# Stage lag between the two interleaved chains of the fast-weight phase

A Trainium2 kernel in raw Bass, reviewed for correctness before it was run.

## The reference

~~~python
import numpy as np
import jax
import jax.numpy as jnp
def _softmax(x, axis=-1):
    return jax.nn.softmax(x, axis=axis)
def _gelu(x):
    return jax.nn.gelu(x, approximate=True)
def _silu(x):
    return jax.nn.silu(x)
def _sigmoid(x):
    return jax.nn.sigmoid(x)
def _layernorm(x, axis=-1, eps=1e-05):
    m = jnp.mean(x, axis=axis, keepdims=True)
    v = jnp.var(x, axis=axis, keepdims=True)
    return (x - m) / jnp.sqrt(v + eps)
def _scatter_add(tgt, idx, src, axis=0):
    return tgt.at[idx].add(src)
def _segment_sum(src, seg, n):
    return jax.ops.segment_sum(src, seg, n)
kernel_name = 'mk_adaln_d1_jaxref_r8_2598e1'
def setup_inputs(seed: int=0):
    np.random.seed(seed)
    _w = jnp.asarray
    def _L0_attn_setup():
        import jax, jax.numpy as jnp
        import numpy as np
        B, L, DIM = (2, 512, 256)
        HEAD_DIM = 128
        H = DIM // HEAD_DIM
        CHUNK = 64
        NS_STEPS = 2
        BASE_LR_INV = float(np.log(np.expm1(0.01)))
        def silu(x):
            return x * jax.nn.sigmoid(x)
        def silu_backprop(dy, x):
            s = jax.nn.sigmoid(x)
            return dy * s * (1.0 + x * (1.0 - s))
        def newtonschulz5(G, steps=NS_STEPS):
            a, b, c = (3.4445, -4.775, 2.0315)
            X = G.astype(jnp.bfloat16)
            X = X / (jnp.linalg.norm(X, axis=(1, 2), keepdims=True) + 1e-07)
            for _ in range(steps):
                A = X @ X.transpose(0, 2, 1)
                Bm = b * A + c * (A @ A)
                X = a * X + Bm @ X
            return X
        key = jax.random.key(seed)
        ks = jax.random.split(key, 8)
        gain = np.sqrt(2.0)
        x = jax.random.normal(ks[0], (B, L, DIM), jnp.float32)
        w0 = jax.random.normal(ks[1], (H, HEAD_DIM, HEAD_DIM), jnp.float32) * (gain / np.sqrt(HEAD_DIM))
        w1 = jax.random.normal(ks[2], (H, HEAD_DIM, HEAD_DIM), jnp.float32) * (gain / np.sqrt(HEAD_DIM))
        w2 = jax.random.normal(ks[3], (H, HEAD_DIM, HEAD_DIM), jnp.float32) * (gain / np.sqrt(HEAD_DIM))
        W_qkv = jax.random.normal(ks[4], (DIM, 3 * DIM), jnp.float32) / np.sqrt(DIM)
        W_lr = jax.random.normal(ks[5], (DIM, 3 * H), jnp.float32) / np.sqrt(DIM)
        b_lr = jnp.zeros((3 * H,), jnp.float32)
        W_proj = jax.random.normal(ks[6], (DIM, DIM), jnp.float32) / np.sqrt(DIM)
        onorm_w = jnp.ones((HEAD_DIM,), jnp.float32)
        return {'x': x, 'w0': w0, 'w1': w1, 'w2': w2, 'W_qkv': W_qkv, 'W_lr': W_lr, 'b_lr': b_lr, 'W_proj': W_proj, 'onorm_w': onorm_w}
    _L0_attn_in = _L0_attn_setup()
    def _L0_ffn_setup():
        import jax, jax.numpy as jnp
        import numpy as np
        TOP_K = 6
        CAP_FACTOR = 2
        def _shared_swiglu(x, wg, wu, wd):
            return jax.nn.silu(x @ wg.T) * (x @ wu.T) @ wd.T
        key = jax.random.key(seed)
        ks = jax.random.split(key, 8)
        B, S, D, E, F, FS = (4, 256, 256, 64, 176, 352)
        scale = jnp.float32(0.02)
        return {'hidden_states': jax.random.normal(ks[0], (B, S, D), jnp.float32), 'gate_w': jax.random.normal(ks[1], (E, D), jnp.float32) * scale, 'w_gate': jax.random.normal(ks[2], (E, F, D), jnp.float32) * scale, 'w_up': jax.random.normal(ks[3], (E, F, D), jnp.float32) * scale, 'w_down': jax.random.normal(ks[4], (E, D, F), jnp.float32) * scale, 'sh_gate': jax.random.normal(ks[5], (FS, D), jnp.float32) * scale, 'sh_up': jax.random.normal(ks[6], (FS, D), jnp.float32) * scale, 'sh_down': jax.random.normal(ks[7], (D, FS), jnp.float32) * scale}
    _L0_ffn_in = _L0_ffn_setup()
    _L0_c = _w((lambda *s: np.random.randn(*s).astype(np.float32) * 0.05)(16, 256))
    _L0_wmod = _w((lambda *s: np.random.randn(*s).astype(np.float32) * 0.05)(256, 6 * 256) * 256 ** (-0.5))
    _d = {'L0_attn_x': _L0_attn_in['x'], 'L0_attn_w0': _L0_attn_in['w0'], 'L0_attn_w1': _L0_attn_in['w1'], 'L0_attn_w2': _L0_attn_in['w2'], 'L0_attn_W_qkv': _L0_attn_in['W_qkv'], 'L0_attn_W_lr': _L0_attn_in['W_lr'], 'L0_attn_b_lr': _L0_attn_in['b_lr'], 'L0_attn_W_proj': _L0_attn_in['W_proj'], 'L0_attn_onorm_w': _L0_attn_in['onorm_w'], 'L0_ffn_gate_w': _L0_ffn_in['gate_w'], 'L0_ffn_w_gate': _L0_ffn_in['w_gate'], 'L0_ffn_w_up': _L0_ffn_in['w_up'], 'L0_ffn_w_down': _L0_ffn_in['w_down'], 'L0_ffn_sh_gate': _L0_ffn_in['sh_gate'], 'L0_ffn_sh_up': _L0_ffn_in['sh_up'], 'L0_ffn_sh_down': _L0_ffn_in['sh_down'], 'L0_c': _L0_c, 'L0_wmod': _L0_wmod}
    _x0 = _d['L0_attn_x']
    _d['L0_attn_x'] = jax.random.normal(jax.random.fold_in(jax.random.key(seed), 1), (16, 256, 256), dtype=_x0.dtype)
    del _x0
    return _d
def reference(L0_attn_x, L0_attn_w0, L0_attn_w1, L0_attn_w2, L0_attn_W_qkv, L0_attn_W_lr, L0_attn_b_lr, L0_attn_W_proj, L0_attn_onorm_w, L0_ffn_gate_w, L0_ffn_w_gate, L0_ffn_w_up, L0_ffn_w_down, L0_ffn_sh_gate, L0_ffn_sh_up, L0_ffn_sh_down, L0_c, L0_wmod):
    def _L0_attn_ref(x, w0, w1, w2, W_qkv, W_lr, b_lr, W_proj, onorm_w):
        import jax, jax.numpy as jnp
        import numpy as np
        B, L, DIM = (2, 512, 256)
        HEAD_DIM = 128
        H = DIM // HEAD_DIM
        CHUNK = 64
        NS_STEPS = 2
        BASE_LR_INV = float(np.log(np.expm1(0.01)))
        def silu(x):
            return x * jax.nn.sigmoid(x)
        def silu_backprop(dy, x):
            s = jax.nn.sigmoid(x)
            return dy * s * (1.0 + x * (1.0 - s))
        def newtonschulz5(G, steps=NS_STEPS):
            a, b, c = (3.4445, -4.775, 2.0315)
            X = G.astype(jnp.bfloat16)
            X = X / (jnp.linalg.norm(X, axis=(1, 2), keepdims=True) + 1e-07)
            for _ in range(steps):
                A = X @ X.transpose(0, 2, 1)
                Bm = b * A + c * (A @ A)
                X = a * X + Bm @ X
            return X
        b, l, d = x.shape
        bh = b * H
        qkv = silu(x @ W_qkv)
        qkv = qkv.reshape(b, l, 3, H, HEAD_DIM).transpose(2, 0, 3, 1, 4).reshape(3, bh, l, HEAD_DIM)
        q, k, v = (qkv[0], qkv[1], qkv[2])
        q = q / (jnp.linalg.norm(q, axis=2, keepdims=True) + 1e-05)
        k = k / (jnp.linalg.norm(k, axis=2, keepdims=True) + 1e-05)
        lr = jax.nn.softplus(x @ W_lr + b_lr + BASE_LR_INV)
        lr = lr.reshape(b, l, 3, H, 1).transpose(2, 0, 3, 1, 4).reshape(3, bh, l, 1)
        lr0, lr1, lr2 = (lr[0], lr[1], lr[2])
        w0b = jnp.tile(w0, (b, 1, 1))
        w1b = jnp.tile(w1, (b, 1, 1))
        w2b = jnp.tile(w2, (b, 1, 1))
        w0n = jnp.linalg.norm(jax.lax.stop_gradient(w0b), axis=1, keepdims=True)
        w1n = jnp.linalg.norm(jax.lax.stop_gradient(w1b), axis=1, keepdims=True)
        w2n = jnp.linalg.norm(jax.lax.stop_gradient(w2b), axis=1, keepdims=True)
        nC = l // CHUNK
        def resh(t):
            return t.reshape(bh, nC, CHUNK, t.shape[-1]).transpose(1, 0, 2, 3)
        qc, kc, vc, l0c, l1c, l2c = map(resh, (q, k, v, lr0, lr1, lr2))
        def step(carry, inp):
            w0_, w1_, w2_ = carry
            qi, ki, vi, lr0i, lr1i, lr2i = inp
            gate = ki @ w0_
            hb = ki @ w2_
            sg = silu(gate)
            hidden = sg * hb
            dhidden = vi @ w1_.transpose(0, 2, 1)
            dhbm = dhidden * sg
            dgate = dhidden * hb
            dgba = silu_backprop(dgate, gate)
            w1g = newtonschulz5(jnp.einsum('bch,bcd->bhd', hidden * lr1i, vi))
            w0g = newtonschulz5(jnp.einsum('bcd,bch->bdh', ki * lr0i, dgba))
            w2g = newtonschulz5(jnp.einsum('bcd,bch->bdh', ki * lr2i, dhbm))
            w1_ = w1_ + w1g
            w0_ = w0_ + w0g
            w2_ = w2_ + w2g
            w0_ = w0_ / (jnp.linalg.norm(w0_, axis=1, keepdims=True) + 1e-05) * w0n
            w1_ = w1_ / (jnp.linalg.norm(w1_, axis=1, keepdims=True) + 1e-05) * w1n
            w2_ = w2_ / (jnp.linalg.norm(w2_, axis=1, keepdims=True) + 1e-05) * w2n
            oi = silu(qi @ w0_) * (qi @ w2_) @ w1_
            return ((w0_, w1_, w2_), oi)
        (_, _, _), out = jax.lax.scan(step, (w0b, w1b, w2b), (qc, kc, vc, l0c, l1c, l2c))
        out = out.transpose(1, 0, 2, 3).reshape(bh, l, HEAD_DIM)
        out = out * jax.lax.rsqrt(jnp.mean(out * out, axis=-1, keepdims=True) + 1e-05) * onorm_w
        out = out.reshape(b, H, l, HEAD_DIM).transpose(0, 2, 1, 3).reshape(b, l, d)
        return out @ W_proj
    def _L0_ffn_ref(hidden_states, gate_w, w_gate, w_up, w_down, sh_gate, sh_up, sh_down):
        import jax, jax.numpy as jnp
        import numpy as np
        TOP_K = 6
        CAP_FACTOR = 2
        def _shared_swiglu(x, wg, wu, wd):
            return jax.nn.silu(x @ wg.T) * (x @ wu.T) @ wd.T
        B, S, D = hidden_states.shape
        E = gate_w.shape[0]
        x = hidden_states.reshape(-1, D)
        N = x.shape[0]
        A = N * TOP_K
        C = CAP_FACTOR * ((A + E - 1) // E)
        scores = jax.nn.softmax(x @ gate_w.T, axis=-1)
        topk_w, topk_idx = jax.lax.top_k(scores, TOP_K)
        topk_w = topk_w / (topk_w.sum(-1, keepdims=True) + 1e-20)
        flat_e = topk_idx.reshape(-1)
        flat_w = topk_w.reshape(-1)
        order = jnp.argsort(flat_e)
        se = flat_e[order]
        st = order // TOP_K
        sw = flat_w[order]
        counts = jnp.bincount(flat_e, length=E)
        offsets = jnp.cumsum(counts) - counts
        pos = jnp.arange(A) - offsets[se]
        valid = pos < C
        pos_c = jnp.minimum(pos, C - 1)
        buf = jnp.zeros((E, C, D), x.dtype).at[se, pos_c].add(jnp.where(valid[:, None], x[st], jnp.zeros((), x.dtype)))
        g = jnp.einsum('ecd,efd->ecf', buf, w_gate)
        u = jnp.einsum('ecd,efd->ecf', buf, w_up)
        eo = jnp.einsum('ecf,edf->ecd', jax.nn.silu(g) * u, w_down)
        gathered = eo[se, pos_c] * (sw * valid.astype(sw.dtype))[:, None]
        y = jnp.zeros_like(x).at[st].add(gathered).reshape(B, S, D)
        return y + _shared_swiglu(hidden_states, sh_gate, sh_up, sh_down)
    x = L0_attn_x
    mod = (_silu(L0_c) @ L0_wmod).reshape(L0_c.shape[0], 6, 1, -1)
    sa, ca, ga, sb, cb, gb = (mod[:, 0], mod[:, 1], mod[:, 2], mod[:, 3], mod[:, 4], mod[:, 5])
    ga = (2 * (ga >= 0) - 1) * jnp.maximum(jnp.abs(ga), 0.25)
    gb = (2 * (gb >= 0) - 1) * jnp.maximum(jnp.abs(gb), 0.25)
    h = _layernorm(x, axis=-1) * (1 + ca) + sa
    x = x + ga * _L0_attn_ref(h, L0_attn_w0, L0_attn_w1, L0_attn_w2, L0_attn_W_qkv, L0_attn_W_lr, L0_attn_b_lr, L0_attn_W_proj, L0_attn_onorm_w)
    h = _layernorm(x, axis=-1) * (1 + cb) + sb
    x = x + gb * _L0_ffn_ref(h, L0_ffn_gate_w, L0_ffn_w_gate, L0_ffn_w_up, L0_ffn_w_down, L0_ffn_sh_gate, L0_ffn_sh_up, L0_ffn_sh_down)
    return x
_drawn_inputs = setup_inputs
def setup_inputs(seed=0):
    import zlib
    import numpy as np
    out = dict(_drawn_inputs(seed))
    spreads = {'L0_attn_b_lr': (0.0, 0.8), 'L0_attn_onorm_w': (1.0, 0.2)}
    factors = {'L0_ffn_gate_w': 8.0,
     'L0_ffn_w_gate': 8.0,
     'L0_ffn_w_up': 8.0,
     'L0_ffn_w_down': 8.0,
     'L0_ffn_sh_gate': 8.0,
     'L0_ffn_sh_up': 8.0,
     'L0_ffn_sh_down': 8.0}
    for name, (base, spread) in spreads.items():
        noise = np.random.default_rng([zlib.crc32(name.encode()), seed]).standard_normal(out[name].shape)
        drawn = base * np.exp(spread * noise) if base else spread * noise
        out[name] = jnp.asarray(drawn.astype(out[name].dtype))
    for name, factor in factors.items():
        out[name] = (out[name] * factor).astype(out[name].dtype)
    return out
~~~

## The kernel before

This version passed the check below.

Parts that the change does not touch are left out, as marked.

~~~python
from contextlib import ExitStack
import numpy as np
import concourse.bass as bass
from concourse import mybir
F32 = mybir.dt.float32
BF16 = mybir.dt.bfloat16
I32 = mybir.dt.int32
ACT = mybir.ActivationFunctionType
ALU = mybir.AluOpType
AX_X = mybir.AxisListType.X
P = 128
B, L, D = 16, 256, 256
H, HD = 2, 128
KD = D // P
N = B * L
UPB = L // P
NLR = 3 * H
CH = 64
NC = L // CH
BG = 4
NG = B // BG
E, TOPK = 64, 6
F, FS = 176, 352
CAP = 2 * ((N * TOPK + E - 1) // E)
CT = CAP // P
TT = N // P
NT = -(-((N * TOPK + E * (P - 1)) // P) // P) * P
WRING = 8
TILES_AHEAD = 8
ACT_SET = "sigmoid_and_others"
BASE_LR_INV = float(np.log(np.expm1(0.01)))
NS_A, NS_B, NS_C = 3.4375, -4.78125, 2.03125
BIG = float(1 << 17)
class PhaseSems:
# ... lines 35 to 38 left out
    def take(self, name):
        self.taken.append(self.nc.alloc_semaphore(name))
# ... lines 41 to 60 left out
def phase_modulation(nc, T):
    with ExitStack() as ctx:
        sems = ctx.enter_context(PhaseSems(nc))
        def sb(name, shape, dt=F32):
            return ctx.enter_context(nc.sbuf_tensor("m_" + name, shape, dt))
# ... lines 66 to 73 left out
        psM = ctx.enter_context(nc.psum_tensor("psM", [P, 3, 512], F32))
# ... lines 75 to 120 left out
def phase_qkv(nc, T):
    with ExitStack() as ctx:
        sems = ctx.enter_context(PhaseSems(nc))
        def sb(name, shape, dt=F32):
            return ctx.enter_context(nc.sbuf_tensor("q_" + name, shape, dt))
        def ps(name, shape, dt=F32):
            return ctx.enter_context(nc.psum_tensor("q_" + name, shape, dt))
# ... lines 128 to 165 left out
        h1 = sig("h1", 1)
        hd = sig("h", 1)
        hps = sig("hps", 1, ahead=True)
        hTd = sig("hT", 1, ahead=True)
        qps = sig("qps", 2, ahead=True)
        exd = sig("ex", 2)
        yd = sig("y", 2, ahead=True)
        zd = sig("z", 2, ahead=True)
        sqd = sig("sq", 2)
        ssd = sig("ss", 2, ahead=True)
        nrd = sig("nrm", 2)
        n1 = sig("n1", 2)
        n2 = sig("n2", 2)
        qkd = sig("qk", 2)
        tps = sig("tps", 2, ahead=True)
        tTd = sig("tT", 2, ahead=True)
        out = sig("out", 6, 16)
        freed = sig("freed", 1, ahead=True)
        block = ctx.enter_context(nc.Block())
        xv = T["x"].rearrange("b (u p) d -> b p u d", p=P)
        @block.sync
        def _(sp):
            def load(b):
                sp.dma_start(x[:, :, :], xv[bass.ds(b, 1), :, :, :].rearrange("b p u d -> (b p) u d")).then_inc(x_in.sem, 16)
                for j, dst in ((1, scale1), (0, shift)):
                    src = T["mod"][bass.ds(b, 1), j, :].broadcast_to([P, D])
                    sp.dma_start(dst[:, :], src).then_inc(x_in.sem, 16)
            load(0)
            sp.dma_start(wqkv[:, :, :], T["wqkv"].rearrange("(k p) n -> p k n", p=P)).then_inc(wload, 16)
            sp.dma_start(wlr[:, :, :], T["wlr"].rearrange("(k p) n -> p k n", p=P)).then_inc(wload, 16)
            sp.dma_start(blr[:, :], T["blr"].rearrange("(a n) -> a n", a=1).broadcast_to([P, NLR])).then_inc(wload, 16)
            freed.prefill(sp)
            with sp.Fori(0, B) as it:
                sp.wait_ge(xnd.sem, xnd.at(it, 2))
                sp.sem_inc(carrier, 1)
                sp.wait_ge(hd.sem, hd.at(it, 1))
                sp.sem_inc(carrier, 1)
                load((it + 1) % B)
                for u in range(UPB):
                    row = it * L + u * P
                    sp.wait_ge(qkd.sem, qkd.at(it, u + 1))
                    sp.dma_start(T["kv"][bass.ds(row, P), :], y[:, u, D:3 * D]).then_inc(out.sem, 16)
                    sp.wait_ge(zd.sem, zd.at(it, u + 1))
                    sp.dma_start(T["zlr"][bass.ds(row, P), :], zl[:, u, :]).then_inc(out.sem, 16)
                    sp.wait_ge(tTd.sem, tTd.at(it, u + 1))
                    sp.sem_inc(carrier, 1)
                    sp.dma_start(T["qkvT"][:, :, bass.ds(row, P)].rearrange("j d t -> d j t"),
                                 tT[:, u, :, :]).then_inc(out.sem, 16)
                sp.wait_ge(out.sem, out.at(it, 6))
                sp.sem_inc(freed.sem, 1)
            sp.wait_ge(x_in.sem, x_in.at(B, 3))
        @block.gpsimd
        def _(pool):
            make_identity(nc, pool, ident[:, :], id_done)
            pool.memset(half[:, :], 0.5).then_inc(consts, 1)
            pool.memset(mhalf[:, :], -0.5).then_inc(consts, 1)
            pool.memset(eps[:, :], 1e-5).then_inc(consts, 1)
            pool.wait_ge(consts, 3)
            with pool.Fori(0, B) as it:
                pool.wait_ge(ag.sem, ag.at(it, 2))
                pool.tensor_tensor(rstd[:, :], aggr[:, :, 1], eps[:, 0:UPB], ALU.add).then_inc(lv.sem, 1)
                pool.wait_ge(lv.sem, lv.at(it, 1))
                pool.tensor_tensor(rstd[:, :], rstd[:, :], mhalf[:, 0:UPB], ALU.pow).then_inc(rs.sem, 1)
                pool.wait_ge(xnd.sem, xnd.at(it, 2))
                pool.wait_ge(x_in.sem, x_in.at(it, 3))
                pool.tensor_tensor(xn[:, :, :], xn[:, :, :], scale1[:, :].unsqueeze(1).broadcast_to([P, UPB, D]),
                                   ALU.mult).then_inc(h1.sem, 1)
                pool.wait_ge(h1.sem, h1.at(it, 1))
                pool.wait_ge(hps.sem, hps.before(it, 1))
                pool.tensor_tensor(hm[:, :, :], xn[:, :, :], shift[:, :].unsqueeze(1).broadcast_to([P, UPB, D]),
                                   ALU.add).then_inc(hd.sem, 1)
                for u in range(UPB):
                    pool.wait_ge(yd.sem, yd.at(it, u + 1))
                    pool.wait_ge(ssd.sem, ssd.before(it, u + 1))
                    pool.tensor_tensor(sq[:, u, :], y[:, u, 0:2 * D], y[:, u, 0:2 * D], ALU.mult).then_inc(sqd.sem, 1)
                for u in range(UPB):
                    pool.wait_ge(ssd.sem, ssd.at(it, u + 1))
                    pool.tensor_tensor(nrm[:, u, :], ssum[:, u, :], half[:, 0:4], ALU.pow).then_inc(nrd.sem, 1)
        @block.tensor
        def _(pe):
            hps.prefill(pe)
            qps.prefill(pe)
            tps.prefill(pe)
            pe.wait_ge(id_done, 2)
            pe.wait_ge(wload, 48)
            with pe.Fori(0, B) as it:
                pe.wait_ge(hd.sem, hd.at(it, 1))
                pe.wait_ge(hTd.sem, hTd.before(it, 1))
                for u in range(UPB):
                    for k in range(KD):
                        mm = pe.transpose(psH[:, u, k, :], hm[:, u, k * P:(k + 1) * P], ident[:, :])
                mm.then_inc(hps.sem, 1)
                pe.wait_ge(hTd.sem, hTd.at(it, 1))
                for u in range(UPB):
                    pe.wait_ge(yd.sem, yd.before(it, u + 1))
                    pe.wait_ge(zd.sem, zd.before(it, u + 1))
                    for lo, hi in ((0, 512), (512, 768)):
                        for k in range(KD):
                            pe.matmul(psQ[:, u, lo:hi], hT[:, u, k, :], wqkv[:, k, lo:hi], start=(k == 0), stop=(k == KD - 1))
                    for k in range(KD):
                        mm = pe.matmul(psQ[:, u, 768:768 + NLR], hT[:, u, k, :], wlr[:, k, :], start=(k == 0), stop=(k == KD - 1))
                    mm.then_inc(qps.sem, 1)
                for u in range(UPB):
                    pe.wait_ge(qkd.sem, qkd.at(it, u + 1))
                    pe.wait_ge(tTd.sem, tTd.before(it, 2) if u == 0 else tTd.at(it, 1))
                    for j in range(3 * H):
                        mm = pe.transpose(psT[:, j * P:(j + 1) * P], y[:, u, j * P:(j + 1) * P], ident[:, :])
                    mm.then_inc(tps.sem, 1)
        @block.scalar
        def _(act):
            hTd.prefill(act)
            tTd.prefill(act)
            act.preload_act_table_set(ACT_SET)
            with act.Fori(0, B) as it:
                act.wait_ge(hps.sem, hps.at(it, 1))
                act.wait_ge(qps.sem, qps.before(it, 2))
                act.activation(hT[:, :, :, :].rearrange("p u k t -> p (u k t)"),
                               psH[:, :, :, :].rearrange("p u k t -> p (u k t)"), ACT.Copy).then_inc(hTd.sem, 1)
                for u in range(UPB):
                    act.wait_ge(qps.sem, qps.at(it, u + 1))
                    act.wait_ge(yd.sem, yd.before(it, u + 1))
                    act.activation(ex[:, u, :], psQ[:, u, 0:768], ACT.Sigmoid).then_inc(exd.sem, 1)
                act.wait_ge(freed.sem, freed.before(it, 1))
                for u in range(UPB):
                    act.wait_ge(tps.sem, tps.at(it, u + 1))
                    act.activation(tT[:, u, :, :].rearrange("p j t -> p (j t)"), psT[:, 0:3 * H * P], ACT.Copy).then_inc(tTd.sem, 1)
        @block.vector
        def _(v):
            yd.prefill(v)
            zd.prefill(v)
            ssd.prefill(v)
            v.wait_ge(wload, 48)
            with v.Fori(0, B) as it:
                v.wait_ge(x_in.sem, x_in.at(it, 3))
                for u in range(UPB):
                    v.bn_stats(stats[:, u, :], x[:, u, :]).then_inc(st.sem, 1)
                for u in range(UPB):
                    v.wait_ge(st.sem, st.at(it, u + 1))
                    v.sem_inc(carrier, 1)
                    v.bn_aggr(aggr[:, u, :], stats[:, u, :]).then_inc(ag.sem, 1)
                v.wait_ge(rs.sem, rs.at(it, 1))
                v.wait_ge(hps.sem, hps.before(it, 1))
                for u in range(UPB):
                    v.tensor_scalar(xn[:, u, :], x[:, u, :], aggr[:, u, 0:1], rstd[:, u:u + 1],
                                    ALU.subtract, ALU.mult).then_inc(xnd.sem, 1)
                v.wait_ge(freed.sem, freed.before(it, 1))
                for u in range(UPB):
                    v.wait_ge(exd.sem, exd.at(it, u + 1))
                    v.scalar_tensor_tensor(out=zl[:, u, :], in0=psQ[:, u, 768:768 + NLR], scalar=BASE_LR_INV,
                                           in1=blr[:, :], op0=ALU.add, op1=ALU.add).then_inc(zd.sem, 1)
                    v.tensor_tensor(y[:, u, :], psQ[:, u, 0:768], ex[:, u, :], ALU.mult).then_inc(yd.sem, 1)
                for u in range(UPB):
                    v.wait_ge(sqd.sem, sqd.at(it, u + 1))
                    v.tensor_reduce(ssum[:, u, :], sq[:, u, :].rearrange("p (j d) -> p j d", d=HD),
                                    AX_X, ALU.add).then_inc(ssd.sem, 1)
                for u in range(UPB):
                    v.wait_ge(nrd.sem, nrd.at(it, u + 1))
                    v.tensor_scalar(nrm[:, u, :], nrm[:, u, :], 1e-5, None, ALU.add).then_inc(n1.sem, 1)
                    v.wait_ge(n1.sem, n1.at(it, u + 1))
                    v.reciprocal(nrm[:, u, :], nrm[:, u, :]).then_inc(n2.sem, 1)
                    v.wait_ge(n2.sem, n2.at(it, u + 1))
                    qk = y[:, u, 0:2 * D].rearrange("p (j d) -> p j d", d=HD)
                    v.tensor_tensor(qk, qk, nrm[:, u, :].unsqueeze(2).broadcast_to([P, 4, HD]),
                                    ALU.mult).then_inc(qkd.sem, 1)
def phase_rates(nc, T):
    with ExitStack() as ctx:
        sems = ctx.enter_context(PhaseSems(nc))
        z, a, lr = (ctx.enter_context(nc.sbuf_tensor(n, [P, TT * NLR], F32)) for n in ("rz", "ra", "rl"))
        s_in, s_neg, s_exp, s_ln, s_lr, s_out = (sems.take("r_" + n) for n in (
            "in", "neg", "exp", "ln", "lr", "out"))
        block = ctx.enter_context(nc.Block())
        @block.sync
        def _(sp):
            sp.dma_start(z[:, :], T["zlr"].rearrange("(p t) j -> p (t j)", p=P)).then_inc(s_in, 16)
            sp.wait_ge(s_lr, 1)
            sp.dma_start(T["lr"].rearrange("(p t) j -> p (t j)", p=P), lr[:, :]).then_inc(s_out, 16)
            sp.wait_ge(s_out, 16)
        @block.vector
        def _(v):
            v.wait_ge(s_in, 16)
            v.scalar_tensor_tensor(out=a[:, :], in0=z[:, :], scalar=-1.0, in1=z[:, :],
                                   op0=ALU.mult, op1=ALU.min).then_inc(s_neg, 1)
            v.wait_ge(s_ln, 1)
            v.scalar_tensor_tensor(out=lr[:, :], in0=z[:, :], scalar=0.0, in1=a[:, :],
                                   op0=ALU.max, op1=ALU.add).then_inc(s_lr, 1)
        @block.scalar
        def _(act):
            act.preload_act_table_set("natural_log_exp_and_others")
            act.wait_ge(s_neg, 1)
            act.activation(a[:, :], a[:, :], ACT.Exp).then_inc(s_exp, 1)
            act.wait_ge(s_exp, 1)
            act.activation(a[:, :], a[:, :], ACT.Ln, bias=1.0).then_inc(s_ln, 1)
def phase_fast_weights(nc, T):
    W1, W2, W0 = 0, 1, 2
    BETA = round(NS_B / NS_C * 64) / 64
    ALPHA = BETA * NS_C / NS_B
    LOTS, Q = 3, 4
    M = LOTS * Q
    STAGES = 16
    TOK, GRAD, TURN, GRAM, NORM, POLY, X2S, TURN2, GRAM2, POLY2, LAST, SQUARE, RENORM, BACK, READ, OUT = range(STAGES)
    LAG = 5
    ITS = NG * NC
    with ExitStack() as ctx:
        sems = ctx.enter_context(PhaseSems(nc))
        def sb(name, shape, dt=F32):
            return ctx.enter_context(nc.sbuf_tensor("f_" + name, shape, dt))
        def sig(name, per, step=1, ahead=False):
            return [Sig(sems, f"f_{name}{x}", per, step, ahead) for x in range(2)]
        identb = sb("identb", [P, P], BF16)
        identf = sb("identf", [P, P])
        ones_b = sb("ones_b", [P, 1], BF16)
        ones_f = sb("ones_f", [P, P])
        beta_i = sb("beta_i", [P, P], BF16)
        half = sb("half", [P, M])
        WT = sb("WT", [P, LOTS, 2, Q, P])
        Wn = sb("Wn", [P, LOTS, 2, Q, P])
        wn0 = sb("wn0", [P, M])
        qT = sb("qT", [P, 2, H, 2, CH])
        kvT = sb("kvT", [P, 2, 2 * H, 2, CH])
        kv = sb("kv", [P, 2, 2 * D])
        lr = sb("lr", [P, 2, NLR])
        s, sg, us, hid, dhb, dg1, dg = (sb(n, [P, 2, D]) for n in ("s", "sg", "us", "hid", "dhb", "dg1", "dg"))
        X, XT, sq, A, Bm, X2, X2T, A2, B2, g3 = (sb(n, [P, 2, LOTS, Q, P], BF16) for n in (
            "X", "XT", "sq", "A", "Bm", "X2", "X2T", "A2", "B2", "g3"))
        t3 = sb("t3", [P, 2, LOTS, Q, P])
        wsq = sb("wsq", [P, 2, LOTS, Q, P])
        ssb, nb = (sb(n, [P, 2, M], BF16) for n in ("ssb", "nb"))
        rowsq, r, r2, wss, wnr, wsc = (sb(n, [P, 2, M]) for n in ("rowsq", "r", "r2", "wss", "wnr", "wsc"))
        zs, zg, zT = (sb(n, [P, 2, Q * CH]) for n in ("zs", "zg", "zT"))
        ob = sb("ob", [P, 2, D])
        prod = ctx.enter_context(nc.psum_tensor("prod", [P, 2, LOTS, 512], F32))
        turn = ctx.enter_context(nc.psum_tensor("turn", [P, 2, 2 * 512], BF16))
        consts, preload, initn, firstsq, cleared, carrier = (sems.take("f_" + n) for n in (
            "consts", "preload", "initn", "firstsq", "cleared", "carrier"))
        init = sig("init", 12, 16)
        k_in = sig("k_in", 8, 16)
        q_in = sig("q_in", 2, 16)
        tok = sig("tok", 1)
        sd = sig("s", 1)
        sgd = sig("sg", 1)
        ud = sig("u", 1)
        usd = sig("us", 1)
        dg1d = sig("dg1", 1)
        dgd = sig("dg", 1)
        gfirst = sig("gfirst", 1)
        gps = sig("gps", LOTS, ahead=True)
        xd = sig("x", LOTS)
        sqd = sig("sq", LOTS)
        rsp, rsc, totp, ssd, n1, n2, rd, r2d = (sig(n, 1) for n in (
            "rsp", "rsc", "totp", "ss", "n1", "n2", "r", "r2"))
        xtp = sig("xtp", LOTS)
        xtd = sig("xt", LOTS)
        ap_, ad, bp, bd, x2p, x2d, x2tp = (sig(n, LOTS) for n in ("ap", "a", "bp", "b", "x2p", "x2", "x2tp"))
        x2td = sig("x2t", LOTS, ahead=True)
        a2p, a2d, b2p, b2d, t3p, t3d, g3d, wu, wsqd = (sig(n, LOTS) for n in (
            "a2p", "a2", "b2p", "b2", "t3p", "t3", "g3", "wu", "wsq"))
        wssd, wn1, wn2, wn3, wscd = (sig(n, 1) for n in ("wss", "wn1", "wn2", "wn3", "wsc"))
        wtd = sig("wt", LOTS)
        wnp = sig("wnp", LOTS)
        wnd = sig("wn", LOTS)
        gtp = sig("gtp", 1, ahead=True)
        zsd = sig("zs", 1)
        zgd = sig("zg", 1)
        ztd = sig("zt", 1)
        op = sig("op", 1, ahead=True)
        obd = sig("ob", 1, ahead=True)
        out = sig("out", 2, 16)
        block = ctx.enter_context(nc.Block())
        qkvT = T["qkvT"].rearrange("j d (g x s c t) -> x j d g s c t", g=NG, x=2, s=2, c=NC)
        kvv = T["kv"].rearrange("(g x s c t) n -> x s g c t n", g=NG, x=2, s=2, c=NC)
        lrv = T["lr"].rearrange("(g x s c t) n -> x s g c t n", g=NG, x=2, s=2, c=NC)
        ov = T["o"].rearrange("(g x s c t) n -> x s g c t n", g=NG, x=2, s=2, c=NC)
        names = ("w1", "w2", "w0")
        def flat(a):
            return a.rearrange("p q n -> p (q n)")
        def bcast(a, x, m):
            return a[:, x, m * Q:(m + 1) * Q].unsqueeze(2).broadcast_to([P, Q, P])
        def bank(x, m):
            return prod[:, x, m, :].rearrange("p (q n) -> p q n", q=Q)
        def token_banks(x):
            return tuple(prod[:, x, m, 0:D] for m in range(LOTS))
        def both_chains(eng, stages):
            def one(s, x, it):
                if s in stages:
                    stages[s](x, it)
            for s in range(STAGES):
                one(s, 0, 0)
                if s >= LAG:
                    one(s - LAG, 1, 0)
            with eng.Fori(1, ITS) as it:
                for s in range(STAGES):
                    one(s, 0, it)
                    if s < LAG:
                        one(s - LAG + STAGES, 1, it - 1)
                    else:
                        one(s - LAG, 1, it)
            for s in range(STAGES - LAG, STAGES):
                one(s, 1, ITS - 1)
        @block.sync
        def _(sp):
            for w, n in enumerate(names):
                src = T[n + "T"].rearrange("h p n -> p h n")
                sp.dma_start(WT[:, w, 0, 0:2, :], src).then_inc(preload, 16)
            sp.wait_ge(initn, 3)
            def load_weights(x, g):
                sp.wait_ge(op[x].sem, op[x].before(4 * g, 1))
                sp.sem_inc(carrier, 1)
                for w, n in enumerate(names):
                    for dst, key in ((WT, n + "T"), (Wn, n)):
                        for b2 in range(2):
                            sp.dma_start(dst[:, w, x, 2 * b2:2 * b2 + 2, :], T[key].rearrange("h p n -> p h n")).then_inc(init[x].sem, 16)
            def load_kv(x, g, c):
                it = g * NC + c
                sp.wait_ge(gps[x].sem, gps[x].before(it, LOTS))
                sp.sem_inc(carrier, 1)
                for j in range(2 * H):
                    sp.dma_start(kvT[:, x, j, :, :], qkvT[x, 2 + j, :, bass.ds(g, 1), :, bass.ds(c, 1), :]
                                 .rearrange("d g s c t -> d (g s c) t")).then_inc(k_in[x].sem, 16)
                for s2 in range(2):
                    rows = slice(CH * s2, CH * s2 + CH)
                    sp.dma_start(kv[rows, x, :], kvv[x, s2, bass.ds(g, 1), bass.ds(c, 1), :, :]
                                 .rearrange("g c t n -> (g c t) n")).then_inc(k_in[x].sem, 16)
                    sp.dma_start(lr[rows, x, :], lrv[x, s2, bass.ds(g, 1), bass.ds(c, 1), :, :]
                                 .rearrange("g c t n -> (g c t) n")).then_inc(k_in[x].sem, 16)
            def load_q(x, g, c):
                sp.wait_ge(gtp[x].sem, gtp[x].before(g * NC + c, 1))
                sp.sem_inc(carrier, 1)
                for j in range(H):
                    sp.dma_start(qT[:, x, j, :, :], qkvT[x, j, :, bass.ds(g, 1), :, bass.ds(c, 1), :]
                                 .rearrange("d g s c t -> d (g s c) t")).then_inc(q_in[x].sem, 16)
            with sp.Fori(0, NG) as g:
                for x in range(2):
                    load_kv(x, g, 0)
                    load_weights(x, g)
                    load_q(x, g, 0)
                with sp.Fori(1, NC) as c:
                    for x in range(2):
                        load_kv(x, g, c)
                    for x in range(2):
                        load_q(x, g, c)
        @block.tensor
        def _(pe):
            for sg_ in (gps, gtp, op):
                for x in range(2):
                    sg_[x].prefill(pe)
            pe.wait_ge(consts, 6)
            def tokens(x, it):
                pe.wait_ge(k_in[x].sem, k_in[x].at(it, 8))
                pe.wait_ge(init[x].sem, init[x].at(it // NC, 12))
                pe.wait_ge(obd[x].sem, obd[x].before(it, 1))
                gate, hb, dh = token_banks(x)
                for w, j0, dst, src in ((W0, 0, gate, Wn), (W2, 0, hb, Wn), (W1, 2, dh, WT)):
                    for h in range(H):
                        for b2 in range(2):
                            mm = pe.matmul(dst[CH * b2:CH * b2 + CH, h * HD:(h + 1) * HD],
                                           kvT[:, x, j0 + h, b2, :], src[:, w, x, 2 * b2 + h, :], start=True, stop=True)
                mm.then_inc(tok[x].sem, 1)
            def grads(x, it):
                pe.wait_ge(dgd[x].sem, dgd[x].at(it, 1))
                for b2 in range(2):
                    if b2:
                        pe.wait_ge(gfirst[x].sem, gfirst[x].at(it, 1))
                    for m in range(LOTS):
                        for h in range(H):
                            rows, cols = slice(CH * b2, CH * b2 + CH), slice(h * HD, (h + 1) * HD)
                            kk, vv = kv[rows, x, cols], kv[rows, x, D + h * HD:D + (h + 1) * HD]
                            lhsT, rhs = {W1: (hid[rows, x, cols], vv), W2: (kk, dhb[rows, x, cols]),
                                         W0: (kk, dg[rows, x, cols])}[m]
                            mm = pe.matmul(bank(x, m)[:, 2 * b2 + h, :], lhsT, rhs, start=True, stop=True)
                        if b2:
                            mm.then_inc(gps[x].sem, 1)
                    if not b2:
                        mm.then_inc(gfirst[x].sem, 1)
            def turned(x, it, m, src, ready, evicted, done):
                pe.wait_ge(ready[x].sem, ready[x].at(it, m + 1))
                if m == 2:
                    pe.wait_ge(evicted[x].sem, evicted[x].at(it, 1))
                for q in range(Q):
                    mm = pe.transpose(turn[:, m % 2, q * P:(q + 1) * P], src[:, x, m, q, :], identb[:, :])
                mm.then_inc(done[x].sem, 1)
            def turn_x(x, it):
                if x:
                    pe.wait_ge(x2td[0].sem, x2td[0].at(it, LOTS))
                else:
                    pe.wait_ge(x2td[1].sem, x2td[1].before(it, LOTS))
                for m in range(LOTS):
                    turned(x, it, m, X, xd, xtd, xtp)
                pe.wait_ge(sqd[x].sem, sqd[x].at(it, LOTS))
                for m in range(LOTS):
                    for q in range(Q):
                        mm = pe.matmul(prod[:, x, 2, m * Q + q:m * Q + q + 1], sq[:, x, m, q, :], ones_b[:, :], start=True, stop=True)
                mm.then_inc(rsp[x].sem, 1)
            def gram(x, it):
                pe.wait_ge(rsc[x].sem, rsc[x].at(it, 1))
                pe.matmul(prod[:, x, 2, 32:32 + M], ones_f[:, :], rowsq[:, x, :], start=True, stop=True).then_inc(totp[x].sem, 1)
                for m in range(LOTS):
                    pe.wait_ge(xtd[x].sem, xtd[x].at(it, m + 1))
                    if m == 2:
                        pe.wait_ge(ssd[x].sem, ssd[x].at(it, 1))
                    for q in range(Q):
                        mm = pe.matmul(bank(x, m)[:, q, :], XT[:, x, m, q, :], XT[:, x, m, q, :], start=True, stop=True)
# ... lines 567 to 658 left out
        def _(v):
# ... lines 660 to 734 left out
            def renorm(x, it):
# ... lines 736 to 742 left out
                for m in range(LOTS):
                    W = WT[:, m, x, :, :]
# ... lines 745 to 754 left out
        def _(pool):
# ... lines 756 to 767 left out
            def update(x, it):
                for m in range(LOTS):
                    W = WT[:, m, x, :, :]
# ... lines 771 to 787 left out
def phase_project(nc, T):
    with ExitStack() as ctx:
        sems = ctx.enter_context(PhaseSems(nc))
        def sb(name, shape, dt=F32):
            return ctx.enter_context(nc.sbuf_tensor("p_" + name, shape, dt))
        def ps(name, shape, dt=F32):
            return ctx.enter_context(nc.psum_tensor("p_" + name, shape, dt))
        def sig(name, per, step=1, ahead=False):
            return Sig(sems, "p_" + name, per, step, ahead)
        KS = 3
        TAIL = FS - 2 * P
# ... lines 799 to 1042 left out
def phase_route(nc, T, dest, wk, slots, need, freed):
    EP = E + 2
    with ExitStack() as ctx:
        sems = ctx.enter_context(PhaseSems(nc))
        def sb(name, shape, dt=F32):
            return ctx.enter_context(nc.sbuf_tensor("t_" + name, shape, dt))
# ... lines 1049 to 1055 left out
        M = sb("M", [P, TT, E])
# ... lines 1057 to 1078 left out
        psC = ctx.enter_context(nc.psum_tensor("t_psC", [P, 4, 512], F32))
        psI = ctx.enter_context(nc.psum_tensor("t_psI", [P, NT], F32))
        psE = ctx.enter_context(nc.psum_tensor("t_psE", [P, 512], F32))
# ... lines 1082 to 1232 left out
def phase_experts(nc, T, slots, need, freed):
    NB = WRING
    TI = 8
    TAIL = F - P
    GB = 8
    OB = 4
    NI = NT // TI
    with ExitStack() as ctx:
        sems = ctx.enter_context(PhaseSems(nc))
        def sb(name, shape, dt=F32):
            return ctx.enter_context(nc.sbuf_tensor("e_" + name, shape, dt))
        def ps(name, shape, dt=F32):
            return ctx.enter_context(nc.psum_tensor("e_" + name, shape, dt))
# ... lines 1246 to 1417 left out
def phase_combine(nc, T, dest, wk):
    with ExitStack() as ctx:
        sems = ctx.enter_context(PhaseSems(nc))
        def sb(name, shape, dt=F32):
            return ctx.enter_context(nc.sbuf_tensor("c_" + name, shape, dt))
# ... lines 1423 to 1499 left out
SCRATCH_KIND = "Internal"
# ... lines 1501 to 1504 left out
def program(nc, T):
# ... lines 1506 to 1510 left out
    with ExitStack() as ctx:
        dest = ctx.enter_context(nc.sbuf_tensor("dest", [P, TT, 8], I32))
        wk = ctx.enter_context(nc.sbuf_tensor("wk", [P, TOPK, TT], F32))
        slots = ctx.enter_context(nc.sbuf_tensor("slots", [P, NT], I32))
        need = ctx.enter_context(nc.sbuf_tensor("need", [1, NT], I32))
        freed = ctx.enter_context(nc.sbuf_tensor("freed", [1, E], I32))
# ... lines 1517 to 1519 left out
_INS = [("x", "L0_attn_x", None), ("w0", "L0_attn_w0", None), ("w1", "L0_attn_w1", None), ("w2", "L0_attn_w2", None),
# ... lines 1521 to 1526 left out
def kernel(**inputs):
# ... lines 1528 to 1533 left out
    for key, name, perm in _INS:
# ... lines 1535 to 1537 left out
        tensors[key] = nc.dram_tensor(f"in_{key}", a.shape, _mybir.dt.from_np(a.dtype), kind="ExternalInput").ap()
    for key, shape in scratch_shapes().items():
        tensors[key] = nc.dram_tensor(f"scratch_{key}", shape, F32, kind=SCRATCH_KIND).ap()
    tensors["out"] = nc.dram_tensor("out_0_dram", (B, L, D), F32, kind="ExternalOutput").ap()
# ... lines 1542 to 1545 left out
~~~

## The change

The fast-weight phase runs two independent chains of batches through the same sixteen stages, interleaved on every engine so that one chain's work fills the other's waits. The change shortens the offset between the chains from five stages to three. The second chain then starts sooner, and the prologue and epilogue, where only one chain is active, get shorter. Buffers and semaphores stay as they were, since nearly all of them are held per chain.

~~~diff
--- before.py
+++ after.py
@@ -362,9 +362,9 @@
     LOTS, Q = 3, 4
     M = LOTS * Q
     STAGES = 16
     TOK, GRAD, TURN, GRAM, NORM, POLY, X2S, TURN2, GRAM2, POLY2, LAST, SQUARE, RENORM, BACK, READ, OUT = range(STAGES)
-    LAG = 5
+    LAG = 3
     ITS = NG * NC
     with ExitStack() as ctx:
         sems = ctx.enter_context(PhaseSems(nc))
         def sb(name, shape, dt=F32):
~~~

## The check

The check is the build for the chip, then a run in the instruction-level simulator with its race detector on. The run must end, and the outputs must be finite and agree with the reference within bounds. The ways it can end:

A. it passes
B. a data race: two accesses to the same memory (SBUF, PSUM or DRAM) that nothing orders, a PSUM bank conflict among them
C. a semaphore race: a wait that different increments can meet, or an increment or clear that is not ordered with a wait and can change what the wait sees
D. deadlock or hang: instructions wait on each other for ever, whether the build finds the cycle, the simulator stops, or the run times out
E. NaN or inf turns up in an output or on the way
F. wrong values: finite, but they differ from the reference by more than the check allows
G. a read of memory that was never written or still holds another tile's data, or an access out of bounds
H. the build refuses the kernel: no space, an operand or instruction that the hardware rules do not allow, or a check of the builder such as low-precision accumulation
I. the chip stops the program with an error

## The review, before the run

`LAG` is used only in `both_chains`, which sets the program order of the two chains on an engine. The stage functions, their waits and the buffer sizes do not change. The question is therefore whether some cross-chain dependency relied on the old order.

**Buffers held per chain.** `prod` is `[P, 2, LOTS, 512]` fp32, so each chain has three banks of its own. `X`, `XT`, `sq`, `A`, `Bm`, `X2`, `X2T`, `t3`, `WT`, `Wn`, `kv`, `kvT`, `qT` and `ob` all carry an index over x. Their signals come in pairs from `sig`. A different interleaving adds no conflict there.

**Loop coverage.** With LAG = 3 the prologue issues chain 1 stages 0..12 of trip 0. The loop issues stages 13..15 of `it - 1` and then 0..12 of `it`, and the tail issues 13..15 of the last trip. Every (stage, chain, trip) appears exactly once, so totals of increments per semaphore hold.

**The shared buffer.** `turn` is `[P, 2, 2*512]` bf16, two PSUM banks with no chain index. `turned` writes `turn[:, m % 2, ...]` for either chain. Each chain uses it at TURN (stage 2), and the names `x2tp`/`x2td` show that it does so again at TURN2 (stage 7). Ownership passes through the head of `turn_x`:

- chain 1: `pe.wait_ge(x2td[0].sem, x2td[0].at(it, LOTS))`
- chain 0: `pe.wait_ge(x2td[1].sem, x2td[1].before(it, LOTS))`

Chain 1 may start TURN only after chain 0 has evicted all three lots of TURN2 in the same trip. This is also what keeps the two chains from overwriting each other in `turn`, so a data race is not the likely outcome.

**Order on the tensor queue.** The tensor engine meets its waits in program order, so its own TURN2 of chain 0 must be issued before chain 1's TURN. In `both_chains`, chain 1's stage 2 follows chain 0's stage 2 + LAG.

- LAG = 5: chain 0 stage 7, then chain 1 stage 2. TURN2 is already issued, exactly at the limit.
- LAG = 3: chain 0 stage 5 (POLY), then chain 1 stage 2 (TURN). Chain 0's TURN2 is two steps later in the same queue.

In the unrolled prologue at trip 0 the tensor queue reads: TOK0, GRAD0, TURN0, GRAM0, TOK1, then GRAD1, POLY0, TURN1, with TURN2 of chain 0 still to come. `x2td` is declared `ahead=True` with three increments a trip, so its prefill leaves it at 3, and `at(0, 3)` asks for 6.

The missing three increments follow eviction of the TURN2 transposes, signalled by `x2tp[0]`. Those transposes sit behind the blocked wait. No other engine can supply them, because only the tensor engine writes the transposes. The tensor engine waits on its own later work.

The prefill cannot satisfy the wait. If `at` ignored it, the same convention in `phase_qkv` (`hTd.at(it, 1)` on a prefilled signal) would pass early, and that version ran clean.

**The opposite handover.** Chain 0's TURN of trip `it` needs chain 1's TURN2 of `it - 1`. That is issued at s = 7 + 3 = 10 of the previous pass, well before s = 2. This direction is safe.

**Earlier work.** The phases before this one are untouched. Up to the stall the per-chain signals order everything as before, so an earlier race report is unlikely. Numerics, shapes, space and initialisation are unaffected, and no output is produced after the stall.

Least trust: chain 1's wait at the head of `turn_x`, against the new position of TURN in the queue. The TURN2 body and the eviction code are not shown, but the signal names and the exact fit of 7 − 2 = 5 leave little room.

Chances: A 3%, B 2%, C 1%, D 92%, E 0.5%, F 0.5%, G 0.5%, H 0.5%, I 0%.

Forecast: D

## The result

The version deadlocked.

~~~text
DeadlockException: Deadlock detected!
simulate(): machine quiescent with 34 timeline(s) still parked — deadlock:
  core 0 I-1729: parked on SemWait { wait: SyncWait { sync_type: semaphore, id: 151, ant_name: Some("f_xtp1"), wait_mode: sem_ge_imm, wait_value: Some(1), wait_reg: None }, receive_overhead_ns: 8 }
  core 0 I-1731: parked on DeviceAcquire { device: Engine { engine: Activation, component: WAIT_STAGE }, role: OTHER, parts: DeviceParts { mask: 65535, mode: 0 } }
  core 0 I-1733: parked on DeviceAcquire { device: Engine { engine: Activation, component: WAIT_STAGE }, role: OTHER, parts: DeviceParts { mask: 65535, mode: 0 } }
  core 0 I-1735: parked on DeviceAcquire { device: Engine { engine: Activation, component: WAIT_STAGE }, role: OTHER, parts: DeviceParts { mask: 65535, mode: 0 } }
  core 0 I-1737: parked on DeviceAcquire { device: Engine { engine: Activation, component: WAIT_STAGE }, role: OTHER, parts: DeviceParts { mask: 65535, mode: 0 } }
  core 0 I-1739: parked on DeviceAcquire { device: Engine { engine: Activation, component: WAIT_STAGE }, role: OTHER, parts: DeviceParts { mask: 65535, mode: 0 } }
  core 0 I-1741: parked on DeviceAcquire { device: Engine { engine: Activation, component: WAIT_STAGE }, role: OTHER, parts: DeviceParts { mask: 65535, mode: 0 } }
  core 0 I-1743: parked on DeviceAcquire { device: Engine { engine: Activation, component: WAIT_STAGE }, role: OTHER, parts: DeviceParts { mask: 65535, mode: 0 } }
  core 0 I-1745: parked on DeviceAcquire { device: Engine { engine: Activation, component: WAIT_STAGE }, role: OTHER, parts: DeviceParts { mask: 65535, mode: 0 } }
  core 0 I-1753: parked on DeviceAcquire { device: Engine { engine: Activation, component: ISSUE_QUEUE }, role: OTHER, parts: DeviceParts { mask: 65535, mode: 0 } }
  core 0 I-2081: parked on SemWait { wait: SyncWait { sync_type: semaphore, id: 135, ant_name: Some("f_rsp1"), wait_mode: sem_ge_imm, wait_value: Some(1), wait_reg: None }, receive_overhead_ns: 7 }
  core 0 I-2083: parked on DeviceAcquire { device: Engine { engine: DVE, component: WAIT_STAGE }, role: OTHER, parts: DeviceParts { mask: 65535, mode: 0 } }
  core 0 I-2085: parked on DeviceAcquire { device: Engine { engine: DVE, component: WAIT_STAGE }, role: OTHER, parts: DeviceParts { mask: 65535, mode: 0 } }
  core 0 I-2087: parked on DeviceAcquire { device: Engine { engine: DVE, component: WAIT_STAGE }, role: OTHER, parts: DeviceParts { mask: 65535, mode: 0 } }
  core 0 I-2089: parked on DeviceAcquire { device: 
~~~

## The repair

A later version passed the same check. Against the failing version:

~~~diff
--- before.py
+++ after.py
@@ -357,19 +357,19 @@
             act.activation(a[:, :], a[:, :], ACT.Ln, bias=1.0).then_inc(s_ln, 1)
 def phase_fast_weights(nc, T):
     W1, W2, W0 = 0, 1, 2
     BETA = round(NS_B / NS_C * 64) / 64
     ALPHA = BETA * NS_C / NS_B
     LOTS, Q = 3, 4
     M = LOTS * Q
     STAGES = 16
     TOK, GRAD, TURN, GRAM, NORM, POLY, X2S, TURN2, GRAM2, POLY2, LAST, SQUARE, RENORM, BACK, READ, OUT = range(STAGES)
-    LAG = 3
+    LAG = 6
     ITS = NG * NC
     with ExitStack() as ctx:
         sems = ctx.enter_context(PhaseSems(nc))
         def sb(name, shape, dt=F32):
             return ctx.enter_context(nc.sbuf_tensor("f_" + name, shape, dt))
         def sig(name, per, step=1, ahead=False):
             return [Sig(sems, f"f_{name}{x}", per, step, ahead) for x in range(2)]
         identb = sb("identb", [P, P], BF16)
         identf = sb("identf", [P, P])
~~~

## Why

The fault is the constant `LAG = 3` set against a cross-chain wait in `turn_x` that needs an offset of at least five.

`turn` has no chain index: `turn[:, m % 2, q * P:(q + 1) * P]` is written for both chains. Chain 1 takes it over through the head of `turn_x`, `pe.wait_ge(x2td[0].sem, x2td[0].at(it, LOTS))`. That asks for all three of chain 0's `x2td` increments of the same trip. By the names `x2tp` and `x2td`, these follow the eviction of chain 0's TURN2 transposes. That code is in the lines left out.

In the list of stages TURN is 2 and TURN2 is 7. In `both_chains`, step s issues chain 0's stage s first and then chain 1's stage `s - LAG`. Chain 1's TURN is therefore issued at s = 2 + LAG, and chain 0's TURN2 at s = 7.

With LAG = 3 the unrolled prologue of trip 0 gives this order:

- s = 2: chain 0 TURN.
- s = 3: chain 0 GRAM, then chain 1 TOK.
- s = 4: chain 0 NORM, then chain 1 GRAD.
- s = 5: chain 0 POLY, then chain 1 TURN. The waiter is here, at the head of `turn_x`.
- s = 7: chain 0 TURN2. The holder is here, behind the waiter on the same tensor queue.

The wait at s = 5 needs work that the tensor engine reaches only at s = 7. The tensor engine therefore waits for itself.

The message fits. Activation is parked on `f_xtp1` with value 1, and DVE on `f_rsp1` with value 1. `xtp[1]` is first raised by the first `turned` call of chain 1's `turn_x`, and `rsp[1]` by its last matmul. Value 1 is the first increment of either signal, so trip 0 is meant. Both engines are waiting for a `turn_x` of chain 1 that has not completed its first lot. The lines on `DeviceAcquire` for the same two engines are instructions queued behind those two waits. They are consequences.

The repair is the single line `LAG = 6`. Chain 1's TURN moves to s = 8, one step after chain 0's TURN2 at s = 7, so the increments it needs come from work already issued. That cures the cycle. The wait stays in place and still guards `turn`, so the check is not merely silenced.

The version with LAG = 5 passed too. There both stages fall at s = 7, and chain 0 is issued first within a step. Five is the smallest offset this wait allows. LAG = 4 would put TURN at s = 6, still ahead of s = 7, and should stop in the same way (not run).

The opposite wait, `x2td[1].before(it, LOTS)`, sets a ceiling. Chain 1's TURN2 of the trip before must be issued before chain 0's TURN at s = 2. It is issued at 7 + LAG, less 16 if it wraps into the next pass, so LAG may be at most 10 by this count (7 to 10 not run). At LAG = 6 it falls at s = 13 of the previous pass.

Three things are not settled. The printed message is cut off before any line for the tensor engine, so its parking place is inferred. The body of `Sig`, the TURN2 stage and the tensor engine's table of stages are left out, so that `turn_x` is run as stage TURN is read from the names. Nothing shown says why 6 was chosen over 5, since both pass.

## On a chip

Yes, the kernel would hang on a chip and end in a timeout. The Trainium skill's page "Debugging Trainium Hangs" lists an unsatisfiable set of semaphore waits among the causes of a hang, and "TensorE: Matmul & The Clock Gate" says that matmuls keep program order and only weight loads are pulled ahead, so the TURN2 transposes cannot overtake the blocked wait.

## The review in hindsight

The review named the cause and the letter. The deciding step was to leave the per-chain buffers aside and look for one without a chain index. That led to `turn`, and from there to the two waits at the head of `turn_x`.

It then turned the semaphore question into one of queue order: "the tensor engine meets its waits in program order, so its own TURN2 of chain 0 must be issued before chain 1's TURN". Counting stage 2 + LAG against stage 7 gave the limit of 5 and the shortfall at 3.

Two checks closed the ways out. The prefill of `x2td` was counted (3 against the 6 asked for), so the wait could not pass early. The reverse handover was placed at s = 10 and found safe, which left a single cycle.

The two semaphores waited on in the printed part of the message, `f_xtp1` and `f_rsp1`, are raised inside the `turn_x` call that the review predicted would stall. It stated that the TURN2 body was inferred from signal names, and the runs at 5 and 6 agree with that inference.

## What to carry to other kernels

When a change moves the offset between interleaved chains, list every wait of one chain on another chain's signal, and find where each engine issues the producer of that signal and the work that this producer waits for in its turn. Any of that work on the waiter's own in-order queue must come before the wait; if it comes later, the engine waits for itself, even when another engine raises the signal, as the evicting engine does here. Buffers without a chain index are the place to start, since their handover carries such waits. Work out both bounds, because the handover in the other direction can limit the offset from above.
